# Shorter vector chains: ELU+1 split between the scalar and vector engines, and a reworked Newton reciprocal square root

A Trainium2 kernel in raw Bass, reviewed for correctness before it was run.

## The reference

~~~python
import numpy as np
import jax
import jax.numpy as jnp
def _softmax(x, axis=-1):
    return jax.nn.softmax(x, axis=axis)
def _gelu(x):
    return jax.nn.gelu(x, approximate=True)
def _silu(x):
    return jax.nn.silu(x)
def _sigmoid(x):
    return jax.nn.sigmoid(x)
def _layernorm(x, axis=-1, eps=1e-05):
    m = jnp.mean(x, axis=axis, keepdims=True)
    v = jnp.var(x, axis=axis, keepdims=True)
    return (x - m) / jnp.sqrt(v + eps)
def _scatter_add(tgt, idx, src, axis=0):
    return tgt.at[idx].add(src)
def _segment_sum(src, seg, n):
    return jax.ops.segment_sum(src, seg, n)
kernel_name = 'mk_conv_attn_hybrid_d2_conv_nchw256_r4_91917a'
def setup_inputs(seed: int=0):
    np.random.seed(seed)
    _w = jnp.asarray
    def _rec_inputs():
        import jax
        import jax.numpy as jnp
        _gk = jax.random.key(seed)
        x = 7.22e-05 + 1 * jax.random.normal(jax.random.fold_in(_gk, 1), (32, 64, 32, 32), jnp.float32)
        return x
    x = _rec_inputs()
    def _L0_conv_setup():
        import jax, jax.numpy as jnp
        import numpy as np
        B, C, H, W = (32, 64, 32, 32)
        IC, MC, OC = (16, 16, 64)
        key = jax.random.key(seed)
        k = jax.random.split(key, 7)
        s = 1.0 / np.sqrt(C)
        s2 = 1.0 / np.sqrt(IC * MC)
        return {'x': jax.random.normal(k[0], (B, C, H, W), dtype=jnp.float32), 'info_w': jax.random.uniform(k[1], (IC, C), jnp.float32, -s, s), 'info_b': jax.random.uniform(k[2], (IC,), jnp.float32, -s, s), 'mask_w': jax.random.uniform(k[3], (MC, C), jnp.float32, -s, s), 'mask_b': jax.random.uniform(k[4], (MC,), jnp.float32, -s, s), 'out_w': jax.random.uniform(k[5], (OC, IC * MC), jnp.float32, -s2, s2), 'out_b': jax.random.uniform(k[6], (OC,), jnp.float32, -s2, s2)}
    _L0_conv_all = _L0_conv_setup()
    _L0_conv_in = {k: v for k, v in _L0_conv_all.items() if k in ('info_w', 'info_b', 'mask_w', 'mask_b', 'out_w', 'out_b')}
    del _L0_conv_all
    def _L1_attn_setup():
        import jax, jax.numpy as jnp
        import numpy as np
        NHEAD = 8
        ATT_EPS = 1e-06
        LN_EPS = 1e-05
        def _layernorm(x, g, b):
            mu = jnp.mean(x, axis=-1, keepdims=True)
            var = jnp.mean(jnp.square(x - mu), axis=-1, keepdims=True)
            return (x - mu) * jax.lax.rsqrt(var + LN_EPS) * g + b
        key = jax.random.key(seed)
        ks = jax.random.split(key, 7)
        N, L, C = (4, 4096, 64)
        s = 1.0 / np.sqrt(C)
        return {'x': jax.random.normal(ks[0], (N, L, C), jnp.float32), 'Wq': jax.random.normal(ks[1], (C, C), jnp.float32) * s, 'Wk': jax.random.normal(ks[2], (C, C), jnp.float32) * s, 'Wv': jax.random.normal(ks[3], (C, C), jnp.float32) * s, 'Wm': jax.random.normal(ks[4], (C, C), jnp.float32) * s, 'W1': jax.random.normal(ks[5], (2 * C, 2 * C), jnp.float32) * (1.0 / np.sqrt(2 * C)), 'W2': jax.random.normal(ks[6], (2 * C, C), jnp.float32) * (1.0 / np.sqrt(2 * C)), 'g1': jnp.ones((C,), jnp.float32), 'b1': jnp.zeros((C,), jnp.float32), 'g2': jnp.ones((C,), jnp.float32), 'b2': jnp.zeros((C,), jnp.float32)}
    _L1_attn_all = _L1_attn_setup()
    _L1_attn_in = {k: v for k, v in _L1_attn_all.items() if k in ('Wq', 'Wk', 'Wv', 'Wm', 'W1', 'W2', 'g1', 'b1', 'g2', 'b2')}
    del _L1_attn_all
    def _L1_ffn_setup():
        import jax, jax.numpy as jnp
        import numpy as np
        B, T, D, H, E = (16, 1024, 64, 128, 8)
        key = jax.random.key(seed)
        ks = jax.random.split(key, 5)
        x = jax.random.normal(ks[0], (B, T, D), dtype=jnp.float32)
        gate_w = jax.random.normal(ks[1], (D, E), dtype=jnp.float32) * 0.02
        gate_b = jnp.zeros((E,), dtype=jnp.float32)
        W1 = jax.random.normal(ks[2], (E, D, H), dtype=jnp.float32) * 0.02
        b1 = jnp.zeros((E, H), dtype=jnp.float32)
        W2 = jax.random.normal(ks[3], (E, H, D), dtype=jnp.float32) * 0.02
        b2 = jnp.zeros((E, D), dtype=jnp.float32)
        return {'x': x, 'gate_w': gate_w, 'gate_b': gate_b, 'W1': W1, 'b1': b1, 'W2': W2, 'b2': b2}
    _L1_ffn_all = _L1_ffn_setup()
    _L1_ffn_in = {k: v for k, v in _L1_ffn_all.items() if k in ('gate_w', 'gate_b', 'W1', 'b1', 'W2', 'b2')}
    del _L1_ffn_all
    return {'x': x, 'L0_conv_info_w': _L0_conv_in['info_w'], 'L0_conv_info_b': _L0_conv_in['info_b'], 'L0_conv_mask_w': _L0_conv_in['mask_w'], 'L0_conv_mask_b': _L0_conv_in['mask_b'], 'L0_conv_out_w': _L0_conv_in['out_w'], 'L0_conv_out_b': _L0_conv_in['out_b'], 'L1_attn_Wq': _L1_attn_in['Wq'], 'L1_attn_Wk': _L1_attn_in['Wk'], 'L1_attn_Wv': _L1_attn_in['Wv'], 'L1_attn_Wm': _L1_attn_in['Wm'], 'L1_attn_W1': _L1_attn_in['W1'], 'L1_attn_W2': _L1_attn_in['W2'], 'L1_attn_g1': _L1_attn_in['g1'], 'L1_attn_b1': _L1_attn_in['b1'], 'L1_attn_g2': _L1_attn_in['g2'], 'L1_attn_b2': _L1_attn_in['b2'], 'L1_ffn_gate_w': _L1_ffn_in['gate_w'], 'L1_ffn_gate_b': _L1_ffn_in['gate_b'], 'L1_ffn_W1': _L1_ffn_in['W1'], 'L1_ffn_b1': _L1_ffn_in['b1'], 'L1_ffn_W2': _L1_ffn_in['W2'], 'L1_ffn_b2': _L1_ffn_in['b2']}
def reference(x, L0_conv_info_w, L0_conv_info_b, L0_conv_mask_w, L0_conv_mask_b, L0_conv_out_w, L0_conv_out_b, L1_attn_Wq, L1_attn_Wk, L1_attn_Wv, L1_attn_Wm, L1_attn_W1, L1_attn_W2, L1_attn_g1, L1_attn_b1, L1_attn_g2, L1_attn_b2, L1_ffn_gate_w, L1_ffn_gate_b, L1_ffn_W1, L1_ffn_b1, L1_ffn_W2, L1_ffn_b2):
    import jax
    import jax.numpy as jnp
    def _L0_conv_ref(x, info_w, info_b, mask_w, mask_b, out_w, out_b):
        import jax, jax.numpy as jnp
        import numpy as np
        B, C, H, W = (32, 64, 32, 32)
        IC, MC, OC = (16, 16, 64)
        info = jax.nn.relu(jnp.einsum('ic,bchw->bihw', info_w, x) + info_b[None, :, None, None])
        mask = jax.nn.sigmoid(jnp.einsum('mc,bchw->bmhw', mask_w, x) + mask_b[None, :, None, None])
        expanded = (mask[:, :, None, :, :] * info[:, None, :, :, :]).reshape(x.shape[0], MC * IC, x.shape[2], x.shape[3])
        out = jax.nn.relu(jnp.einsum('oe,behw->bohw', out_w, expanded) + out_b[None, :, None, None])
        return out
    def _L1_attn_ref(x, Wq, Wk, Wv, Wm, W1, W2, g1, b1, g2, b2):
        import jax, jax.numpy as jnp
        import numpy as np
        NHEAD = 8
        ATT_EPS = 1e-06
        LN_EPS = 1e-05
        def _layernorm(x, g, b):
            mu = jnp.mean(x, axis=-1, keepdims=True)
            var = jnp.mean(jnp.square(x - mu), axis=-1, keepdims=True)
            return (x - mu) * jax.lax.rsqrt(var + LN_EPS) * g + b
        N, L, C = x.shape
        H = NHEAD
        D = C // H
        q = (x @ Wq).reshape(N, L, H, D)
        k = (x @ Wk).reshape(N, L, H, D)
        v = (x @ Wv).reshape(N, L, H, D)
        Q = jax.nn.elu(q) + 1.0
        K = jax.nn.elu(k) + 1.0
        v = v / L
        KV = jnp.einsum('nshd,nshv->nhdv', K, v)
        Z = 1.0 / (jnp.einsum('nlhd,nhd->nlh', Q, K.sum(axis=1)) + ATT_EPS)
        msg = jnp.einsum('nlhd,nhdv,nlh->nlhv', Q, KV, Z) * L
        msg = msg.reshape(N, L, C) @ Wm
        msg = _layernorm(msg, g1, b1)
        h = jnp.concatenate([x, msg], axis=-1) @ W1
        h = jax.nn.relu(h) @ W2
        msg = _layernorm(h, g2, b2)
        return x + msg
    def _L1_ffn_ref(x, gate_w, gate_b, W1, b1, W2, b2):
        import jax, jax.numpy as jnp
        import numpy as np
        B, T, D, H, E = (16, 1024, 64, 128, 8)
        Bb, Tt, Dd = x.shape
        Ee = gate_w.shape[1]
        xf = x.reshape(-1, Dd)
        N = xf.shape[0]
        logits = xf @ gate_w + gate_b
        probs = jax.nn.softmax(logits, axis=-1)
        top2_vals, top2_idx = jax.lax.top_k(probs, 2)
        cw = jnp.zeros((N, Ee), dtype=xf.dtype).at[jnp.arange(N)[:, None], top2_idx].add(top2_vals)
        def step(acc, params):
            w1, bb1, w2, bb2, we = params
            h = jax.nn.gelu(xf @ w1 + bb1, approximate=False)
            y = h @ w2 + bb2
            return (acc + we[:, None] * y, None)
        out, _ = jax.lax.scan(step, jnp.zeros_like(xf), (W1, b1, W2, b2, cw.T))
        return out.reshape(Bb, Tt, Dd)
    def _gn(v, G=32, eps=1e-05):
        B_, C_, H_, W_ = v.shape
        g = v.reshape(B_, G, C_ // G, H_, W_)
        m = jnp.mean(g, axis=(2, 3, 4), keepdims=True)
        s = jnp.var(g, axis=(2, 3, 4), keepdims=True)
        return ((g - m) / jnp.sqrt(s + eps)).reshape(v.shape)
    def _ln_c(v, eps=1e-06):
        m = jnp.mean(v, axis=1, keepdims=True)
        s = jnp.var(v, axis=1, keepdims=True)
        return (v - m) / jnp.sqrt(s + eps)
    def _ln_t(v, eps=1e-05):
        m = jnp.mean(v, axis=-1, keepdims=True)
        s = jnp.var(v, axis=-1, keepdims=True)
        return (v - m) / jnp.sqrt(s + eps)
    def _to_tokens(v):
        B_, C_, H_, W_ = v.shape
        return v.reshape(B_, C_, H_ * W_).transpose(0, 2, 1)
    def _from_tokens(t, like):
        B_, C_, H_, W_ = like.shape
        return t.transpose(0, 2, 1).reshape(B_, C_, H_, W_)
    x = x + _L0_conv_ref(_gn(x), L0_conv_info_w, L0_conv_info_b, L0_conv_mask_w, L0_conv_mask_b, L0_conv_out_w, L0_conv_out_b)
    t = _to_tokens(x)
    t = t + _L1_attn_ref(_ln_t(t), L1_attn_Wq, L1_attn_Wk, L1_attn_Wv, L1_attn_Wm, L1_attn_W1, L1_attn_W2, L1_attn_g1, L1_attn_b1, L1_attn_g2, L1_attn_b2)
    t = t + _L1_ffn_ref(_ln_t(t), L1_ffn_gate_w, L1_ffn_gate_b, L1_ffn_W1, L1_ffn_b1, L1_ffn_W2, L1_ffn_b2)
    x = _from_tokens(t, x)
    return x
_drawn_inputs = setup_inputs
def setup_inputs(seed=0):
    import zlib
    import numpy as np
    out = dict(_drawn_inputs(seed))
    spreads = {'L1_attn_g1': (1.0, 0.2),
     'L1_attn_b1': (0.0, 0.1),
     'L1_attn_g2': (1.0, 0.2),
     'L1_attn_b2': (0.0, 0.1),
     'L1_ffn_gate_b': (0.0, 0.8),
     'L1_ffn_b1': (0.0, 0.8),
     'L1_ffn_b2': (0.0, 0.8)}
    factors = {'L0_conv_mask_w': 2.686, 'L1_ffn_gate_w': 6.185, 'L1_ffn_W1': 8.0, 'L1_ffn_W2': 8.0}
    for name, (base, spread) in spreads.items():
        noise = np.random.default_rng([zlib.crc32(name.encode()), seed]).standard_normal(out[name].shape)
        drawn = base * np.exp(spread * noise) if base else spread * noise
        out[name] = jnp.asarray(drawn.astype(out[name].dtype))
    for name, factor in factors.items():
        out[name] = (out[name] * factor).astype(out[name].dtype)
    return out
~~~

## The kernel before

This version passed the check below.

Parts that the change does not touch are left out, as marked.

~~~python
from contextlib import ExitStack
import numpy as np
import concourse.bass as bass
from concourse import mybir
F32 = mybir.dt.float32
F32R = mybir.dt.float32r
I32 = mybir.dt.int32
ALU = mybir.AluOpType
ACT = mybir.ActivationFunctionType
AX_X = mybir.AxisListType.X
P = 128
C = 64
IMGS = 32
T = 1024
PAIRS = IMGS // 2
G = 2
GROUPS = PAIRS // G
CH = 512
NCH = T // CH
TB = T // P
IC = 16
E = 8
HD = 8
HID = 128
EP = E // 2
CH_UNITS = E * NCH
US = G * CH_UNITS
VW = P + 2
LN_EPS = 1e-5
ATT_EPS = 1e-6
LNS = 4
COLS = {}
# ... lines 33 to 40 left out
NW = _at
B_IM, B_OUT, G1, B1, G2, B2, B1E, B2E = 0, 1, 2, 3, 4, 5, 8, 16
NREP = 6
NSEL = 2 * EP
NORMS = 2 * TB
FAR = 1e30
HEADS = P // HD
RSQRT_GUESS = float(0x5F3759DF - 0x400000 - 0x80000000)
SCHEDULE = [
# ... lines 50 to 66 left out
CHAIN_STEPS = 11 * (1 + sum(name.startswith("rstd") for name, _ in SCHEDULE))
ROUTER_STEPS = 13
ROUTER = ("gates", "gate_tokens", "gate_exp", "choose_1", "choose_2", "gate_rows", "weights_1")
FIRST, SECOND = "H", "Y"
BATCH = 2
BATCHES = US // BATCH
ALL = "".join(steps for _, steps in SCHEDULE)
TAIL = "".join(steps for _, steps in SCHEDULE[:[name for name, _ in SCHEDULE].index("first_unit")])
assert ALL.count(FIRST) == ALL.count(SECOND) == BATCHES and TAIL.endswith(SECOND)
assert FIRST + FIRST not in ALL + ALL and SECOND + SECOND not in ALL + ALL
def build(nc, x, wpack, w1e, reps, out):
    xd = x.rearrange("(n two) c t -> n (two c) t", two=2)
    od = out.rearrange("(n two) c t -> n (two c) t", two=2)
    with ExitStack() as ctx:
        def sb(name, shape, dt=F32):
            return ctx.enter_context(nc.sbuf_tensor(name, shape, dt))
        def sem(name):
            return ctx.enter_context(nc.semaphore(name))
        def sems(name):
            return [sem(f"{name}{g}") for g in range(G)]
        W = sb("W", [P, NW])
        X = sb("X", [P, G, T])
        XB = sb("XB", [P, 2, G, T])
        XN = sb("XN", [P, G, T])
        T1 = sb("T1", [P, G, T])
        T2 = sb("T2", [P, G, T])
        BIG = sb("BIG", [P, G, 4, T])
        IM = sb("IM", [P, G, T], F32R)
        XF = sb("XF", [P, 2, G, T])
        CWB = sb("CWB", [P, G, E, T])
        RT = sb("RT", [P, G, 5 * P + NORMS])
        CWR = sb("CWR", [P, G, P])
        gates_hbm = nc.dram_tensor("gates_hbm", (G, 2 * E, T), F32).ap()
        KVM = sb("KVM", [P, G, P])
        KS = sb("KS", [P, G, 2, HEADS])
        SPREAD = sb("SPREAD", [P, P])
        GWZ = sb("GWZ", [P, 3 * 2 * E])
        GB = sb("GB", [P, 1])
        SM = sb("SM", [P, 4, G, NORMS])
        H = sb("H", [P, 2, 2, CH])
        TM = sb("TM", [P, 2, CH])
        WMC = sb("WMC", [P, P])
        W2C = sb("W2C", [P, C])
        W1G = sb("W1G", [P, HID])
        BH = sb("BH", [P, 1])
        BT = sb("BT", [P, 1])
        W1E = sb("W1E", [P, E, HID])
        B2S = sb("B2S", [P, 2, EP])
        REP = sb("REP", [P, NREP, P], F32R)
        ST = sb("ST", [P, G, 32])
        def psum(name, columns):
            return ctx.enter_context(nc.psum_tensor(name, [P, columns], F32))
        R = [psum(f"R{s}", T) for s in range(G)]
        HP = [psum(f"HP{k}", 2 * CH) for k in range(BATCH)]
        FREE = 2 * BATCH
        YP = [HP[k][:, 0:CH] for k in range(BATCH)]
        YR = [R[k // NCH][:, CH * (k % NCH):CH * (k % NCH) + CH] for k in range(FREE)]
# ... lines 124 to 136 left out
        Q = [BIG[:, s, 0, :] for s in range(G)]
        K = [BIG[:, s, 1, :] for s in range(G)]
        V = [BIG[:, s, 2:4, :].rearrange("p a t -> p (a t)")[:, 0:TB * VW].rearrange("p (j c) -> p j c", c=VW)
             for s in range(G)]
        KX = T1[:, :, 0:P]
        KXT = T1[:, :, P:2 * P]
        U = [[BIG[:, s, k, :] for k in range(2)] for s in range(G)]
        RZ = BIG[:, 0, 2, 0:CH]
        LG = BIG[:, 1, 0, 0:T // 4]
        HA = [[BIG[:, s, 2 + k, :] for k in range(2)] for s in range(G)]
        HR = [BIG[:, k // 2, 2 * (k % 2), :].rearrange("p (k t) -> p k t", k=2) for k in range(FREE)]
# ... lines 148 to 160 left out
        gn_done = sem("gn_done")
        im_ps = sem("im_ps")
        im_act = sem("im_act")
        hl_high = sem("hl_high")
        hl_done = sem("hl_done")
        rep_ps = sems("rep_ps")
        ir_done = sems("ir_done")
        prod_done = sems("prod_done")
        oc_ps = sems("oc_ps")
        oc_act = sems("oc_act")
        x1_done = sems("x1_done")
        ln_ps = sems("ln_ps")
        ln_sq = sems("ln_sq")
        ln_stat = sems("ln_stat")
        ln_tok = sems("ln_tok")
        ln_back = sems("ln_back")
        xb_part = sems("xb_part")
        xs_done = sems("xs_done")
        msg_norm = sems("msg_norm")
        qk_ps = sems("qk_ps")
        qk_exp = sems("qk_exp")
        qk_min = sems("qk_min")
        qk_done = sems("qk_done")
        kv_ps = sems("kv_ps")
        kx_done = sems("kx_done")
        ks_done = sems("ks_done")
        kvt_ps = sems("kvt_ps")
        kvt_done = sems("kvt_done")
        kvm_ps = sems("kvm_ps")
        kvm_done = sems("kvm_done")
        den_ps = sem("den_ps")
        den_eps = sem("den_eps")
        rz_ps = sems("rz_ps")
        num_done = sems("num_done")
        h_in = sem("h_in")
        den_done = sem("den_done")
        num_ps = sems("num_ps")
        msg_done = sems("msg_done")
        u_in = sems("u_in")
        h_ps = sems("h_ps")
        h_done = sems("h_done")
        y2_ps = sems("y2_ps")
        y2_done = sems("y2_done")
# ... lines 204 to 230 left out
        PIECES = pieces(range(G))
        BOTH = range(G)
        def nth(n, s, c=None):
            if c is None:
                return (n - 1) * G + s + 1
# ... lines 236 to 238 left out
        LAST = NCH - 1
# ... lines 240 to 295 left out
        def _(sp):
# ... lines 297 to 312 left out
            def parts(a, b, par):
# ... lines 314 to 330 left out
                def spread(s):
                    for signal, experts in ((cw_first[s], slice(0, 2)), (cw_rest[s], slice(2, E))):
                        for k in range(2):
                            rows = gates_hbm[s, E * k:E * k + E, :][experts]
                            sp.dma_start(CWB[img(k), s, experts, :],
                                         rows.unsqueeze(0).broadcast_to([C, experts.stop - experts.start, T]))\
                                .then_inc(signal, 16)
                def last_weights():
                    if exists(a - 1):
# ... lines 340 to 350 left out
        def _(pe):
# ... lines 352 to 354 left out
            mm(YP[0][:, P:P + C], w("w2_t"), w("center")[:, 0:C], start=True, stop=True)
            mm(YP[0][:, P + C:P + C + 1], w("w1"), col(B1), start=True, stop=True).then_inc(prep_pe, 1)
            def parts(a, b, par):
                def group_stats():
                    for s in range(G):
                        pe.wait_ge(gn_stat, nth(a + 1, s))
                        mm(R[s][:, 0:2], w("pairavg"), ST[:, s, 12:14], start=True, stop=True).then_inc(gn_avg, 1)
                def info_mask(s):
                    pe.wait_ge(gn_done, nth(a + 1, s))
# ... lines 364 to 366 left out
                def replicate(n, slots):
# ... lines 368 to 370 left out
                    for s, c in pieces(slots):
# ... lines 372 to 377 left out
                        else:
                            pe.wait_ge(prod_done[s], at(a * 4 + (n + 1) // 3 + n // 3, c))
                        mm(R[s][:, half(c)], REP[:, n, :], IM[:, s, half(c)], start=True, stop=True).then_inc(rep_ps[s], 1)
                def conv_out(slots):
                    for s, c in pieces(slots):
                        pe.wait_ge(prod_done[s], at(a * 4 + 4, c))
                        for h in range(2):
                            for k in range(2):
                                last = mm(R[s][img(k), half(c)], w("ow")[:, C * h:C * h + C],
                                          BIG[:, s, 2 * k + h, half(c)], start=(h == 0), stop=(h == 1))
                        last.then_inc(oc_ps[s], 1)
                def blocks(c):
                    return range(c * TB // NCH, (c + 1) * TB // NCH)
                def tokens(s, c, src):
                    for j in blocks(c):
                        last = nc.tensor.transpose(R[s][:, P * j:P * j + P], src[:, s, P * j:P * j + P], w("ident"))
                    return last
                def centre_1(slots):
                    for s, c in pieces(slots):
                        pe.wait_ge(x1_done[s], at(a + 1, c))
                        by_token(s, c, X, w("center")).then_inc(ln_ps[s], 1)
                def features_1(slots):
                    for s, c in pieces(slots):
                        pe.wait_ge(ln_tok[s], at(a * LNS + 1, c))
                        for j in blocks(c):
                            last = nc.tensor.transpose(R[s][:, P * j:P * j + P], V[s][:, j, 0:P], w("ident"))
                        last.then_inc(ln_back[s], 1)
                def features(k, slots):
                    for s, c in pieces(slots):
                        pe.wait_ge(ln_tok[s], at(a * LNS + k, c))
                        tokens(s, c, T1).then_inc(ln_back[s], 1)
                def query(slots):
                    for s, c in pieces(slots):
                        pe.wait_ge(xb_part[s], at(a + 1, c))
                        mm(R[s][:, half(c)], w("wq"), XN[:, s, half(c)], start=True, stop=True).then_inc(qk_ps[s], 1)
                def by_token(s, c, src, weights):
                    for j in blocks(c):
                        last = mm(R[s][:, P * j:P * j + P], src[:, s, P * j:P * j + P], weights,
                                  start=True, stop=True)
                    return last
                def key(slots):
                    for s, c in pieces(slots):
                        pe.wait_ge(qk_done[s], at(a * 2 + 1, c))
                        by_token(s, c, XN, w("wk")).then_inc(qk_ps[s], 1)
                def key_value(slots):
                    for s in slots:
                        pe.wait_ge(qk_done[s], at(a * 2 + 2, LAST))
                        pe.wait_ge(ones_set[s], a + 1)
                        for j in range(TB):
                            last = mm(R[s][:, 0:VW], K[s][:, P * j:P * j + P], V[s][:, j, :],
                                      start=(j == 0), stop=(j == TB - 1))
                        last.then_inc(kv_ps[s], 1)
                def kv_turn(slots):
                    for s in slots:
                        pe.wait_ge(kx_done[s], a + 1)
                        pe.wait_ge(ks_done[s], a + 1)
                        nc.tensor.transpose(R[s][:, 0:P], KX[:, s, :], w("ident")).then_inc(kvt_ps[s], 1)
                def kv_values(slots):
                    for s in slots:
                        pe.wait_ge(kvt_done[s], a + 1)
                        mm(R[s][:, 0:P], KXT[:, s, :], w("wv"), start=True, stop=True).then_inc(kvm_ps[s], 1)
                def denominator():
                    pe.wait_ge(ks_done[G - 1], a + 1)
                    for i, (s, c) in enumerate(PIECES):
                        last = mm(R[G - 1][32 * i:32 * i + 32, half(LAST)], KS[:, s, :, :].rearrange("p r h -> p (r h)"),
                                  Q[s][:, half(c)], start=True, stop=True)
                    last.then_inc(den_ps, 1)
                def numerator(slots):
                    for s, c in pieces(slots):
                        if c == 0:
                            pe.wait_ge(kvm_done[s], a + 1)
                        if (s, c) == (G - 1, LAST):
                            pe.wait_ge(den_eps, a + 1)
                        mm(R[s][:, half(c)], KVM[:, s, :], Q[s][:, half(c)], start=True, stop=True).then_inc(num_ps[s], 1)
                def attended(slots):
                    if starting(a):
                        pe.wait_ge(h_in, 16 * G * NCH)
                    pe.wait_ge(den_done, a + 1)
                    for s, c in pieces(slots):
                        i = PIECES.index((s, c))
                        rows = slice(32 * i, 32 * i + HEADS)
                        pe.wait_ge(num_done[s], at(a + 1, c))
                        mm(R[s][:, half(c)], SPREAD[rows, :], RZ[rows, :], start=True, stop=True).then_inc(rz_ps[s], 1)
                def message(slots):
                    for s, c in pieces(slots):
                        pe.wait_ge(msg_done[s], at(a + 1, c))
                        by_token(s, c, T2, WMC[:, :]).then_inc(ln_ps[s], 1)
                def hidden(k, slots):
                    for s, c in pieces(slots):
# ... lines 467 to 473 left out
                def hidden_out(slots):
                    for s, c in pieces(slots):
                        pe.wait_ge(h_done[s], at(a * 2 + 2, c))
                        for k in range(2):
                            last = mm(R[s][img(k), half(c)], W2C[:, :], HA[s][k][:, half(c)],
                                      start=True, stop=True)
                        last.then_inc(y2_ps[s], 1)
                def tokens_3(slots):
                    for s, c in pieces(slots):
                        pe.wait_ge(y2_done[s], at(a + 1, c))
                        tokens(s, c, T1).then_inc(ln_ps[s], 1)
                def centre_4(slots):
                    for s, c in pieces(slots):
                        pe.wait_ge(x2_done[s], at(a + 1, c))
                        by_token(s, c, XB[:, par, :, :], w("center")).then_inc(ln_ps[s], 1)
                def gates():
                    for s in range(G):
                        pe.wait_ge(xf_done[s], at(a + 1, LAST))
                    for part in range(2):
                        for s in range(G):
                            for h in range(2):
                                strip = 32 * (2 * s + h)
                                tokens_4 = XF[:, par, s, :].rearrange("p (q r t) -> p r q t", r=4, t=P)[:, 2 * h + part, :, :]
                                last = mm(R[0][strip:strip + 32, 0:T // 4], GWZ[:, 2 * E * (1 - part):2 * E * (3 - part)], tokens_4,
                                          start=(part == 0), stop=(part == 1))
                    last.then_inc(gate_ps, 1)
                def gate_tokens():
                    pe.wait_ge(lg_copied, a + 1)
                    for q in range(2):
                        last = nc.tensor.transpose(R[1][:, CH + P * q:CH + P * q + P], LG[:, P * q:P * q + P], w("ident"))
                    last.then_inc(lgt_ps, 1)
                def gate_rows():
                    pe.wait_ge(cw_done, a + 1)
                    if exists(a + 1):
                        pe.wait_ge(im_act, nth(a + 2, G - 1, LAST))
                    for s in range(G):
                        last = nc.tensor.transpose(R[s][:, 0:P], RT[:, s, 0:P], w("ident"))
                    last.then_inc(cwt_ps, 1)
                def first_layers(m):
                    for u in batch(m):
# ... lines 514 to 522 left out
                        for k in range(2):
                            last = mm(HP[u % BATCH][:, half(k)], W1E[img(k), e, :], XF[img(k), 1 - par, s, half(c)],
                                      start=True, stop=True)
                        last.then_inc(l1_ps, 1)
                def second_layers(m):
                    for u in batch(m):
# ... lines 529 to 535 left out
                        for k in range(2):
                            last = mm(sums_of(b, u)[img(k), :], w("w2e")[:, C * e:C * e + C], activated(b, u)[:, k, :],
                                      start=True, stop=True)
                        last.then_inc(y_ps, 1)
                def expert(step, m):
                    if step == SECOND:
# ... lines 542 to 563 left out
        def _(act):
            f = nc.scalar.activation
            act.wait_ge(w_in, 16)
            f(BT[:, :], col(B_IM), ACT.Copy, scale=0.5).then_inc(act_prep, 1)
            act.wait_ge(r_in, 16)
            f(REP[:, :, :], raw_reps.rearrange("p (n c) -> p n c", c=P), ACT.Copy).then_inc(act_prep, 1)
            act.wait_ge(act_prep, 1)
            def parts(a, b, par):
                def info_mask(s):
                    for c in range(NCH):
                        act.wait_ge(im_ps, nth(a + 1, s, c))
                        info, mask = slice(C * c, C * c + 32), slice(C * c + 32, C * c + 64)
                        f(T1[0:32, s, half(c)], R[s][info, half(c)], ACT.Relu, bias=col(B_IM, info))
                        f(T1[32:64, s, half(c)], R[s][mask, half(c)], ACT.Tanh, bias=BT[mask, :], scale=0.5)\
                            .then_inc(im_act, 1)
                def info(k, slots):
                    for s, c in pieces(slots):
                        act.wait_ge(rep_ps[s], at(a * NREP + 3 * k + 1, c))
                        f(T2[:, s, half(c)], R[s][:, half(c)], ACT.Copy).then_inc(ir_done[s], 1)
                def conv_out(slots):
                    for s, c in pieces(slots):
                        act.wait_ge(oc_ps[s], at(a + 1, c))
                        f(T1[:, s, half(c)], R[s][:, half(c)], ACT.Relu, bias=col(B_OUT), scale=0.5).then_inc(oc_act[s], 1)
                def square(k, slots):
                    for s, c in pieces(slots):
                        act.wait_ge(ln_ps[s], at(a * LNS + k, c))
                        f(T2[:, s, half(c)], R[s][:, half(c)], ACT.Square).then_inc(ln_sq[s], 1)
                def features_1(slots):
                    for s, c in pieces(slots):
                        act.wait_ge(ln_back[s], at(a * LNS + 1, c))
                        f(XN[:, s, half(c)], R[s][:, half(c)], ACT.Copy)
                        if c == 0 and exists(a - 2):
                            act.wait_ge(out_done[s], a * 16 - 16)
                        f(XB[:, par, s, half(c)], R[s][:, half(c)], ACT.Identity, bias=col(B2)).then_inc(xb_part[s], 1)
                def message_norm(slots):
                    for s, c in pieces(slots):
                        act.wait_ge(ln_back[s], at(a * LNS + 2, c))
                        f(U[s][0][C:P, half(c)], R[s][img(0), half(c)], ACT.Copy)
                        f(U[s][1][C:P, half(c)], R[s][img(1), half(c)], ACT.Copy).then_inc(msg_norm[s], 1)
                def features_4(slots):
                    copy_out(ln_back, a * LNS + 4, XF[:, par, :, :], xf_done, slots)
                def copy_out(ready, n, dst, done, slots):
                    for s, c in pieces(slots):
                        act.wait_ge(ready[s], at(n, c))
                        f(dst[:, s, half(c)], R[s][:, half(c)], ACT.Copy).then_inc(done[s], 1)
                def exponential(n, slots):
                    for s, c in pieces(slots):
                        act.wait_ge(qk_ps[s], at(a * 2 + n, c))
                        f(T1[:, s, half(c)], R[s][:, half(c)], ACT.Exp).then_inc(qk_exp[s], 1)
                def kv_turn(slots):
                    for s in slots:
                        act.wait_ge(kvt_ps[s], a + 1)
                        f(KXT[:, s, :], R[s][:, 0:P], ACT.Copy).then_inc(kvt_done[s], 1)
                def numerator(slots):
                    for s, c in pieces(slots):
                        act.wait_ge(num_ps[s], at(a + 1, c))
                        f(T1[:, s, half(c)], R[s][:, half(c)], ACT.Copy).then_inc(num_done[s], 1)
                def hidden(k, slots):
                    for s, c in pieces(slots):
                        act.wait_ge(h_ps[s], at(a * 2 + k + 1, c))
                        f(HA[s][k][:, half(c)], R[s][:, half(c)], ACT.Relu, bias=BH[:, :]).then_inc(h_done[s], 1)
                def gates():
                    if starting(a):
                        act.wait_ge(gb_in, 16 * P // E)
                    act.wait_ge(gate_ps, a + 1)
                    f(LG[:, :], R[0][:, 0:T // 4], ACT.Identity, bias=GB[:, :]).then_inc(lg_copied, 1)
                def exponential_of_gates():
                    act.wait_ge(lg_shifted, nth(a + 1, G - 1))
                    f(gt(1), gt(0), ACT.Exp).then_inc(gate_exp, 1)
                def gelus(m):
                    for u in batch(m):
                        e = unit(u)[1]
                        act.wait_ge(l1_ps, b * US + u + 1)
                        if last_group(b) and u >= FREE:
                            act.wait_ge(y_ps, b * US + u + 1 - FREE)
                        f(activated(b, u).rearrange("p k t -> p (k t)"), HP[u % BATCH][:, :], ACT.Gelu, bias=col(B1E + e))\
                            .then_inc(gelu_done, 1)
# ... lines 641 to 643 left out
                return {
# ... lines 645 to 651 left out
                    **slotwise("hidden_1", lambda slots: hidden(1, slots)),
                    **slotwise("hidden_out", lambda slots: copy_out(y2_ps, a + 1, T1, y2_done, slots)),
                    **slotwise("tokens_3", lambda slots: square(3, slots)), **slotwise("centre_4", lambda slots: square(4, slots)),
                    **slotwise("features_4", features_4),
                    "gates": gates, "gate_exp": exponential_of_gates,
                }, expert
            turns(act, parts)
        @block.gpsimd
        def _(pool):
            def parts(a, b, par):
                def residual(slots):
                    for s in slots:
                        pool.wait_ge(xb_part[s], at(a + 1, LAST))
                        nc.gpsimd.tensor_tensor(XB[:, par, s, :], XB[:, par, s, :], X[:, s, :], ALU.add)\
                            .then_inc(xs_done[s], 1)
                def sums(m):
                    for u in batch(m):
                        s, e, c = unit(u)
                        pool.wait_ge(comb_done, b * US + u + 1)
                        acc = XB[:, 1 - par, s, half(c)]
                        nc.gpsimd.tensor_tensor(acc, TM[:, u % BATCH, :], acc, ALU.add).then_inc(acc_done, 1)
                def expert(step, m):
                    if step == SECOND:
                        sums(m)
                return slotwise("features_1", residual), expert
            turns(pool, parts)
        @block.vector
        def _(dve):
            v = nc.vector
            def prepare():
                dve.wait_ge(w_in, 16)
                v.tensor_scalar(W1G[:, :], w("w1"), col(G1), None, ALU.mult).then_inc(dve_prep, 1)
                dve.wait_ge(prep_pe, 1)
                v.tensor_copy(WMC[:, :], YP[0][:, 0:P]).then_inc(dve_prep, 1)
                v.tensor_copy(W2C[:, :], YP[0][:, P:P + C]).then_inc(dve_prep, 1)
                v.tensor_copy(BH[:, :], YP[0][:, P + C:P + C + 1]).then_inc(dve_prep, 1)
                v.memset(GWZ[:, :], 0.0).then_inc(dve_prep, 1)
                dve.wait_ge(dve_prep, 5)
                v.tensor_copy(GWZ[:, 2 * E:4 * E], w("gw")).then_inc(dve_prep, 1)
                dve.wait_ge(dve_prep, 6)
                v.memset(ST[:, 0, 30:31], 0.0).then_inc(prep_done, 1)
            def parts(a, b, par):
                steps = {chain: 0, router: 0}
                def link(ins, signal=chain, per_group=CHAIN_STEPS):
                    steps[signal] += 1
                    ins.then_inc(signal, 1)
                    dve.wait_ge(signal, a * per_group + steps[signal])
                def router_link(ins):
                    link(ins, router, ROUTER_STEPS)
                def rsqrt(n, slots):
                    span = slice(slots[0], slots[-1] + 1)
                    hz, t, y = (SM[:, k, span, 0:n] for k in (1, 2, 3))
                    link(v.tensor_scalar(y.bitcast(I32), hz.bitcast(I32), -0.5, RSQRT_GUESS, ALU.mult, ALU.add))
                    for _ in range(3):
                        link(v.tensor_tensor(t, y, y, ALU.mult))
                        link(v.tensor_tensor(t, t, hz, ALU.mult))
                        link(v.scalar_tensor_tensor(out=y, in0=t, scalar=-1.5, in1=y, op0=ALU.add, op1=ALU.mult))
                def channel_stats():
                    for s in range(G):
                        dve.wait_ge(x_in[s], a * 16 + 16)
                        for c in range(NCH):
                            ins = v.bn_stats(ST[:, s, 6 * c:6 * c + 6], X[:, s, half(c)])
                        ins.then_inc(gn_part, 1)
                    for s in range(G):
                        dve.wait_ge(gn_part, nth(a + 1, s))
                        v.memset(ST[:, s, 31:32], 0.0)
                        v.bn_aggr(ST[:, s, 12:14], ST[:, s, 0:12]).then_inc(gn_stat, 1)
                    if starting(a):
                        prepare()
                def group_stats():
                    for s in range(G):
                        dve.wait_ge(gn_avg, nth(a + 1, s))
                        dve.wait_ge(gn_stat, nth(a + 1, s))
                        v.tensor_tensor(ST[:, s, 14:15], ST[:, s, 12:13], R[s][:, 0:1], ALU.subtract)\
                            .then_inc(gn_dev, 1)
                    for s in range(G):
                        dve.wait_ge(gn_dev, nth(a + 1, s))
                        v.scalar_tensor_tensor(out=SM[:, 0, s, 0:1], in0=ST[:, s, 14:15], scalar=ST[:, s, 14:15],
                                               in1=R[s][:, 1:2], op0=ALU.mult, op1=ALU.add).then_inc(gn_var, 1)
                    dve.wait_ge(gn_var, nth(a + 1, G - 1))
                    link(v.tensor_scalar(SM[:, 1, :, 0:1], SM[:, 0, :, 0:1], LN_EPS, 0.5, ALU.add, ALU.mult))
                    rsqrt(1, BOTH)
                def group_norm():
                    for s in range(G):
                        if exists(a - 1):
                            dve.wait_ge(u_in[s], a * 32)
                        v.tensor_scalar(XN[:, s, :], X[:, s, :], R[s][:, 0:1], SM[:, 3, s, 0:1],
                                        ALU.subtract, ALU.mult).then_inc(gn_done, 1)
                def info_mask(s):
                    for c in range(NCH):
                        dve.wait_ge(im_act, nth(a + 1, s, c))
                        high = IM[0:C, s, half(c)]
                        v.tensor_copy(high, T1[0:C, s, half(c)]).then_inc(hl_high, 1)
                        dve.wait_ge(hl_high, nth(a + 1, s, c))
                        v.tensor_tensor(IM[C:P, s, half(c)], T1[0:C, s, half(c)], high.bitcast(F32),
                                        ALU.subtract).then_inc(hl_done, 1)
                def product(k, h, slots):
                    for s, c in pieces(slots):
# ... lines 750 to 752 left out
                        v.scalar_tensor_tensor(out=BIG[:, s, 2 * k + h, half(c)], in0=R[s][:, half(c)], scalar=1.0,
                                               in1=T2[:, s, half(c)], op0=ALU.add, op1=ALU.mult)\
                            .then_inc(prod_done[s], 1)
                def conv_out(slots):
                    for s, c in pieces(slots):
                        dve.wait_ge(oc_act[s], at(a + 1, c))
                        v.tensor_tensor(X[:, s, half(c)], X[:, s, half(c)], T1[:, s, half(c)], ALU.add)\
                            .then_inc(x1_done[s], 1)
                        if c == LAST:
# ... lines 762 to 766 left out
                def squares(k, slots):
                    for s, c in pieces(slots):
                        dve.wait_ge(ln_sq[s], at(a * LNS + k, c))
                        v.reduce_sum(SM[:, 0, s, some_norms(c)], norms(T2[:, s, half(c)]), AX_X).then_inc(ln_stat[s], 1)
                def rstd(k, slots):
                    span = slice(slots[0], slots[-1] + 1)
                    for s in slots:
                        dve.wait_ge(ln_stat[s], at(a * LNS + k, LAST))
                    link(v.tensor_scalar(SM[:, 1, span, :], SM[:, 0, span, :], 0.5 / C, 0.5 * LN_EPS,
                                         ALU.mult, ALU.add))
                    rsqrt(NORMS, slots)
                def scale_values(s):
                    for c in range(NCH):
                        v.tensor_tensor(V[s][:, token_blocks(c), 0:P].rearrange("p j (k c) -> p j k c", c=C),
                                        R[s][:, half(c)].rearrange("p (j k c) -> p j k c", k=2, c=C),
                                        SM[:, 3, s, some_norms(c)].rearrange("p (j k) -> p j k", k=2).unsqueeze(3)
                                        .broadcast_to([P, TB // NCH, 2, C]), ALU.mult).then_inc(ln_tok[s], 1)
                def scale(s):
                    for c in range(NCH):
                        v.tensor_tensor(norms(T1[:, s, half(c)]), norms(R[s][:, half(c)]),
                                        SM[:, 3, s, some_norms(c)].unsqueeze(2)
                                        .broadcast_to([P, NORMS // NCH, C]), ALU.mult).then_inc(ln_tok[s], 1)
                def elu_plus_one(n, dst, slots):
                    for s, c in pieces(slots):
                        dve.wait_ge(qk_exp[s], at(a * 2 + n, c))
                        v.tensor_scalar(T1[:, s, half(c)], T1[:, s, half(c)], 1.0, None, ALU.min).then_inc(qk_min[s], 1)
                    for s, c in pieces(slots):
                        dve.wait_ge(qk_min[s], at(a * 2 + n, c))
                        v.scalar_tensor_tensor(out=dst[s][:, half(c)], in0=R[s][:, half(c)], scalar=0.0, in1=T1[:, s, half(c)],
                                               op0=ALU.max, op1=ALU.add).then_inc(qk_done[s], 1)
                def key_value(slots):
                    for s in slots:
                        dve.wait_ge(kv_ps[s], a + 1)
                        v.tensor_copy(KX[:, s, :], R[s][:, 0:P]).then_inc(kx_done[s], 1)
                        v.tensor_scalar(KS[:, s, :, :], w("headmask").rearrange("p (h d) -> p h d", d=HD)[:, :, 0]
                                        .unsqueeze(1).broadcast_to([P, 2, HEADS]), R[s][:, P:P + 1], None, ALU.mult)\
                            .then_inc(ks_done[s], 1)
                def kv_values(slots):
                    for s in slots:
                        dve.wait_ge(kvm_ps[s], a + 1)
                        v.tensor_tensor(KVM[:, s, :], R[s][:, 0:P], w("headmask"), ALU.mult).then_inc(kvm_done[s], 1)
                def denominator():
                    dve.wait_ge(den_ps, a + 1)
                    v.tensor_scalar(RZ[:, :], R[G - 1][:, half(LAST)], ATT_EPS, None, ALU.add).then_inc(den_eps, 1)
                    dve.wait_ge(den_eps, a + 1)
                    v.reciprocal(RZ[:, :], RZ[:, :]).then_inc(den_done, 1)
                def attended(slots):
                    for s, c in pieces(slots):
                        dve.wait_ge(rz_ps[s], at(a + 1, c))
                        v.tensor_tensor(T2[:, s, half(c)], R[s][:, half(c)], T1[:, s, half(c)], ALU.mult)\
                            .then_inc(msg_done[s], 1)
                def features_3(slots):
                    for s, c in pieces(slots):
# ... lines 820 to 822 left out
                        v.scalar_tensor_tensor(out=XB[:, par, s, half(c)], in0=R[s][:, half(c)], scalar=col(G2),
                                               in1=XB[:, par, s, half(c)], op0=ALU.mult, op1=ALU.add)\
                            .then_inc(x2_done[s], 1)
                best = RT[:, :, 5 * P:5 * P + NORMS]
                def per_token(t):
                    return t.unsqueeze(3).broadcast_to([P, G, 2 * TB, E])
                def first_largest(values, chosen):
                    router_link(v.scalar_tensor_tensor(out=chosen, in0=values, scalar=0.0, op0=ALU.is_equal, op1=ALU.mult,
                                                in1=w("rank").unsqueeze(1).broadcast_to([P, G, P])))
                    router_link(v.reduce_max(best, rows(chosen), AX_X))
# ... lines 833 to 851 left out
                def choose_2():
# ... lines 853 to 859 left out
                    for s in range(G):
                        for k in range(2):
                            ins = v.tensor_tensor(
# ... lines 863 to 865 left out
                                .broadcast_to([P, TB, E]), ALU.mult)
                    ins.then_inc(cw_done, 1)
                def gate_rows():
                    assert steps[router] == ROUTER_STEPS
                    dve.wait_ge(cwt_ps, a + 1)
                    for s in range(G):
                        if exists(a - 1):
                            dve.wait_ge(cw_out, a * 16 * G)
                        ins = v.tensor_copy(CWR[:, s, :], R[s][:, 0:P])
                    ins.then_inc(cwt_done, 1)
                def combine(m):
                    for u in batch(m):
# ... lines 878 to 885 left out
                        v.scalar_tensor_tensor(out=TM[:, u % BATCH, :], in0=sums_of(b, u), scalar=B2S[:, e % 2, e // 2:e // 2 + 1],
                                               in1=CWB[:, s, e, half(c)], op0=ALU.add, op1=ALU.mult).then_inc(comb_done, 1)
                def expert(step, m):
                    if step == SECOND:
# ... lines 890 to 908 left out
def kernel(**inputs):
# ... lines 910 to 947 left out
    put("gb", np.broadcast_to(np.tile(f("L1_ffn_gate_b"), 2 * TB), (P, 2 * TB * E)))
    put("rank", np.broadcast_to(np.tile(np.arange(E, 0, -1, dtype=np.float32), 2 * TB), (P, 2 * TB * E)))
# ... lines 950 to 968 left out
    aps = [nc.dram_tensor(n, a.shape, F32, kind="ExternalInput").ap() for n, a in arrays.items()]
    out = nc.dram_tensor("out", (IMGS, C, T), F32, kind="ExternalOutput").ap()
# ... lines 971 to 974 left out
~~~

## The change

The change shortens two dependent chains on the vector engine. ELU+1 becomes `min(max(q, 0) + 1, exp(q))`: the vector engine builds the clipped linear part in `T2` straight from PSUM while the scalar engine writes the exponential to `T1`, and one SBUF-only minimum joins them. The key projection can then reuse the PSUM half once both reads are done, without waiting for the joined result. The reciprocal square root carries `hy = hz * y` alongside `y`, so each Newton step has two dependent links instead of three.

~~~diff
--- before.py
+++ after.py
@@ -178,9 +178,9 @@
         xs_done = sems("xs_done")
         msg_norm = sems("msg_norm")
         qk_ps = sems("qk_ps")
         qk_exp = sems("qk_exp")
-        qk_min = sems("qk_min")
+        qk_clip = sems("qk_clip")
         qk_done = sems("qk_done")
         kv_ps = sems("kv_ps")
         kx_done = sems("kx_done")
         ks_done = sems("ks_done")
@@ -416,9 +416,10 @@
                                   start=True, stop=True)
                     return last
                 def key(slots):
                     for s, c in pieces(slots):
-                        pe.wait_ge(qk_done[s], at(a * 2 + 1, c))
+                        pe.wait_ge(qk_exp[s], at(a * 2 + 1, c))
+                        pe.wait_ge(qk_clip[s], at(a * 2 + 1, c))
                         by_token(s, c, XN, w("wk")).then_inc(qk_ps[s], 1)
                 def key_value(slots):
                     for s in slots:
                         pe.wait_ge(qk_done[s], at(a * 2 + 2, LAST))
@@ -608,8 +609,10 @@
                         f(dst[:, s, half(c)], R[s][:, half(c)], ACT.Copy).then_inc(done[s], 1)
                 def exponential(n, slots):
                     for s, c in pieces(slots):
                         act.wait_ge(qk_ps[s], at(a * 2 + n, c))
+                        if n == 2:
+                            act.wait_ge(qk_done[s], at(a * 2 + 1, c))
                         f(T1[:, s, half(c)], R[s][:, half(c)], ACT.Exp).then_inc(qk_exp[s], 1)
                 def kv_turn(slots):
                     for s in slots:
                         act.wait_ge(kvt_ps[s], a + 1)
@@ -691,21 +694,25 @@
                 dve.wait_ge(dve_prep, 6)
                 v.memset(ST[:, 0, 30:31], 0.0).then_inc(prep_done, 1)
             def parts(a, b, par):
                 steps = {chain: 0, router: 0}
-                def link(ins, signal=chain, per_group=CHAIN_STEPS):
+                def count(ins, signal=chain):
                     steps[signal] += 1
                     ins.then_inc(signal, 1)
+                def link(ins, signal=chain, per_group=CHAIN_STEPS):
+                    count(ins, signal)
                     dve.wait_ge(signal, a * per_group + steps[signal])
                 def router_link(ins):
                     link(ins, router, ROUTER_STEPS)
                 def rsqrt(n, slots):
                     span = slice(slots[0], slots[-1] + 1)
-                    hz, t, y = (SM[:, k, span, 0:n] for k in (1, 2, 3))
+                    hy, hz, t, y = (SM[:, k, span, 0:n] for k in range(4))
                     link(v.tensor_scalar(y.bitcast(I32), hz.bitcast(I32), -0.5, RSQRT_GUESS, ALU.mult, ALU.add))
-                    for _ in range(3):
-                        link(v.tensor_tensor(t, y, y, ALU.mult))
-                        link(v.tensor_tensor(t, t, hz, ALU.mult))
+                    link(v.tensor_tensor(hy, hz, y, ALU.mult))
+                    for last in (False, False, True):
+                        link(v.tensor_tensor(t, hy, y, ALU.mult))
+                        if not last:
+                            count(v.scalar_tensor_tensor(out=hy, in0=t, scalar=-1.5, in1=hy, op0=ALU.add, op1=ALU.mult))
                         link(v.scalar_tensor_tensor(out=y, in0=t, scalar=-1.5, in1=y, op0=ALU.add, op1=ALU.mult))
                 def channel_stats():
                     for s in range(G):
                         dve.wait_ge(x_in[s], a * 16 + 16)
@@ -787,14 +794,14 @@
                                         SM[:, 3, s, some_norms(c)].unsqueeze(2)
                                         .broadcast_to([P, NORMS // NCH, C]), ALU.mult).then_inc(ln_tok[s], 1)
                 def elu_plus_one(n, dst, slots):
                     for s, c in pieces(slots):
+                        dve.wait_ge(qk_ps[s], at(a * 2 + n, c))
+                        v.tensor_scalar(T2[:, s, half(c)], R[s][:, half(c)], 0.0, 1.0, ALU.max, ALU.add).then_inc(qk_clip[s], 1)
+                    for s, c in pieces(slots):
                         dve.wait_ge(qk_exp[s], at(a * 2 + n, c))
-                        v.tensor_scalar(T1[:, s, half(c)], T1[:, s, half(c)], 1.0, None, ALU.min).then_inc(qk_min[s], 1)
-                    for s, c in pieces(slots):
-                        dve.wait_ge(qk_min[s], at(a * 2 + n, c))
-                        v.scalar_tensor_tensor(out=dst[s][:, half(c)], in0=R[s][:, half(c)], scalar=0.0, in1=T1[:, s, half(c)],
-                                               op0=ALU.max, op1=ALU.add).then_inc(qk_done[s], 1)
+                        dve.wait_ge(qk_clip[s], at(a * 2 + n, c))
+                        v.tensor_tensor(dst[s][:, half(c)], T2[:, s, half(c)], T1[:, s, half(c)], ALU.min).then_inc(qk_done[s], 1)
                 def key_value(slots):
                     for s in slots:
                         dve.wait_ge(kv_ps[s], a + 1)
                         v.tensor_copy(KX[:, s, :], R[s][:, 0:P]).then_inc(kx_done[s], 1)
~~~

## The check

The check is the build for the chip, then a run in the instruction-level simulator with its race detector on. The run must end, and the outputs must be finite and agree with the reference within bounds. The ways it can end:

A. it passes
B. a data race: two accesses to the same memory (SBUF, PSUM or DRAM) that nothing orders, a PSUM bank conflict among them
C. a semaphore race: a wait that different increments can meet, or an increment or clear that is not ordered with a wait and can change what the wait sees
D. deadlock or hang: instructions wait on each other for ever, whether the build finds the cycle, the simulator stops, or the run times out
E. NaN or inf turns up in an output or on the way
F. wrong values: finite, but they differ from the reference by more than the check allows
G. a read of memory that was never written or still holds another tile's data, or an access out of bounds
H. the build refuses the kernel: no space, an operand or instruction that the hardware rules do not allow, or a check of the builder such as low-precision accumulation
I. the chip stops the program with an error

## The review, before the run

**PSUM half `R[s][:, half(c)]` during query and key (least trusted).** `R[s]` is 1024 fp32 columns, so each half is exactly one 2 KiB bank.
- The matmul signals `qk_ps`. Two engines then start from that same value.
- ACT runs `f(T1[:, s, half(c)], R[s][:, half(c)], ACT.Exp)` after `act.wait_ge(qk_ps[s], at(a * 2 + n, c))`.
- DVE runs `v.tensor_scalar(T2[:, s, half(c)], R[s][:, half(c)], 0.0, 1.0, ALU.max, ALU.add)` after `dve.wait_ge(qk_ps[s], at(a * 2 + n, c))`.
- Nothing orders one read against the other. For n = 2, ACT's extra wait is on `qk_done` of n = 1, which says nothing about the clip of n = 2.
- Both read 128 partitions of the same 512 columns. At 0.83 ns per element on ACT and about 1.04 on DVE, each read takes over 400 ns, so they overlap for most of their length.

The Trainium skill's PSUM page says that ScalarE and VectorE must not access one bank and quadrant together. It counts read against read as a collision and reports wrong data for the readers. The old code was safe: DVE's PSUM read waited on `qk_min`, which followed `qk_exp`, so ACT had finished. In the visible steps every other bank goes from one engine to the next through a semaphore: `square` then `scale`, `info` then `product`, `den_eps` before the last `numerator`. This is the one place where two engines are released onto a bank together.

**PE overwriting that bank.** `key` waits for both `qk_exp` and `qk_clip` of n = 1, so both reads have ended. `key_value` waits for `qk_done` of n = 2, which follows both reads of n = 2. Safe.

**T1.** Exp of n = 2 overwrites what the minimum of n = 1 reads. `act.wait_ge(qk_done[s], at(a * 2 + 1, c))` orders it. `KX` reuses T1 only after `kv_ps`, which follows `qk_done` of n = 2. Safe.

**T2.** The earlier ACT write (`square(1)`) is covered by `ln_sq`, and DVE's `reduce_sum` by the `ln_stat` wait in `rstd`. The clip of n = 2 overwrites what the minimum of n = 1 read. `key` no longer waits for `qk_done`, so the clip's wait on `qk_ps` does not order them. A read followed by a later write on one in-order engine should hold, but this is a second, weaker doubt. The later `attended` write is ordered through `kv_ps` and its successors.

**Q and K.** `denominator` and `numerator` on PE come after `key_value`, which waited for the last `qk_done`. Safe.

**Counts.** Per group and slot, `qk_ps`, `qk_exp`, `qk_clip` and `qk_done` each get 2 × NCH = 4 increments, each from a single engine. The `a * 2 + n` indices match. No wait can be met early by another producer.

**Deadlock.** The minimum of n = 1 needs only exp and clip of n = 1. Key needs those same two. Exp of n = 2 needs the minimum of n = 1, which DVE issues before its n = 2 step. There is no cycle.

**rsqrt.** The steps are 1 guess + 1 `hy` + 3 `t` + 2 `hy` + 3 `y` = 10, plus the caller's link = 11. This still matches `CHAIN_STEPS`. The uncounted-wait `hy` update and the following `y` update read `t` and write different slices, and the wait after `y` requires both increments. `hy` takes `SM[:, 0]`, whose variance was already consumed by a linked instruction. The sign flips three times from a negative guess, as before.

**Numerics.** For q > 0, exp(q) ≥ q + 1; for q ≤ 0 the clipped part is 1 and exp(q) ≤ 1. The minimum is therefore ELU + 1 in both cases. Activations are layer-normalised, so exp does not overflow. Carrying `hy` adds a few roundings.

**Shapes and rules.** The clip takes one PSUM input and immediates. The minimum takes two SBUF inputs that both start at partition 0. All tiles of the two are fp32. No new buffer is allocated, and `qk_clip` replaces `qk_min`.

The forecast rests on whether the detector counts two unordered reads of one PSUM bank as a conflict, as the chip does.

A 0.37, B 0.54, C 0.02, D 0.02, E 0.01, F 0.02, G 0.01, H 0.01, I 0.00

Forecast: B

## The result

The version failed with a data race.

~~~text
PsumBankConflict: PSUM bank conflict (core 0): Activation READ(R0) and the earlier DVE READ(R0) both use PSUM bank 0, partitions 0-31, and nothing orders them: the earlier instruction is DVE instruction #82 and engine Activation is only synchronized with DVE instructions through #81. Two engines may not access one 2048-byte PSUM bank within the same 32-partition quadrant at the same time, reads included and whether or not their bytes overlap (here partitions 0-127 on DVE and 0-127 on Activation): the bank is one single-ported RAM per partition and the hardware does not arbitrate. On trn2 the NEFF runs to completion and NRT reports TRAINIUM_NC_ERROR_TYPE_PSUM_COLLISION (NRT_EXEC_COMPLETED_WITH_ERR, code 1004), a colliding read can return corrupted data and a colliding Activation or DVE write is mostly dropped; measured for every pairing of a PE write, an Activation read or write and a DVE read or write in one block, clean across quadrants and across banks. Order the two with a semaphore wait, or put them on different banks. (neuron-cc's scheduler fences such pairs, in a pass concourse does not run; Tile serializes the accesses to each PSUM bank.)
Prior Instruction I-7429 : DVE TensorScalarPtr wait:S[qk_ps0]>=1 out=[dt.float32@T2_set:[[2048, 128], [1, 512]]] in=[dt.float32@R0_set:[[1024, 128], [1, 512]], 0, 1] op0=AluOpType.max reverse0=False op1=AluOpType.add reverse1=False apply_transpose=False is_tensor_scalar_addr=False is_scalar_tensor_tensor=False is_tensor_tensor_scan=False negate_second_output=False  update:S[qk_clip0]++1
Current Instruction I-4948 : ACT Activation wait:S[qk_ps0]>=1 out=[dt.float32@T1_set:[[2048, 128], [1, 512]]] in=[dt.float32@R0_set:[[1024, 128], [1, 512]], 0, 1, 0] func=ActivationFunctionType.Exp  update:S[qk_exp0]++1
~~~

## The repair

A later version passed the same check. Against the failing version:

~~~diff
--- before.py
+++ after.py
@@ -411,19 +411,18 @@
                         pe.wait_ge(xb_part[s], at(a + 1, c))
                         mm(R[s][:, half(c)], w("wq"), XN[:, s, half(c)], start=True, stop=True).then_inc(qk_ps[s], 1)
                 def by_token(s, c, src, weights):
                     for j in blocks(c):
                         last = mm(R[s][:, P * j:P * j + P], src[:, s, P * j:P * j + P], weights,
                                   start=True, stop=True)
                     return last
                 def key(slots):
                     for s, c in pieces(slots):
-                        pe.wait_ge(qk_exp[s], at(a * 2 + 1, c))
                         pe.wait_ge(qk_clip[s], at(a * 2 + 1, c))
                         by_token(s, c, XN, w("wk")).then_inc(qk_ps[s], 1)
                 def key_value(slots):
                     for s in slots:
                         pe.wait_ge(qk_done[s], at(a * 2 + 2, LAST))
                         pe.wait_ge(ones_set[s], a + 1)
                         for j in range(TB):
                             last = mm(R[s][:, 0:VW], K[s][:, P * j:P * j + P], V[s][:, j, :],
                                       start=(j == 0), stop=(j == TB - 1))
@@ -789,22 +788,21 @@
                                         SM[:, 3, s, some_norms(c)].rearrange("p (j k) -> p j k", k=2).unsqueeze(3)
                                         .broadcast_to([P, TB // NCH, 2, C]), ALU.mult).then_inc(ln_tok[s], 1)
                 def scale(s):
                     for c in range(NCH):
                         v.tensor_tensor(norms(T1[:, s, half(c)]), norms(R[s][:, half(c)]),
                                         SM[:, 3, s, some_norms(c)].unsqueeze(2)
                                         .broadcast_to([P, NORMS // NCH, C]), ALU.mult).then_inc(ln_tok[s], 1)
                 def elu_plus_one(n, dst, slots):
                     for s, c in pieces(slots):
-                        dve.wait_ge(qk_ps[s], at(a * 2 + n, c))
+                        dve.wait_ge(qk_exp[s], at(a * 2 + n, c))
                         v.tensor_scalar(T2[:, s, half(c)], R[s][:, half(c)], 0.0, 1.0, ALU.max, ALU.add).then_inc(qk_clip[s], 1)
                     for s, c in pieces(slots):
-                        dve.wait_ge(qk_exp[s], at(a * 2 + n, c))
                         dve.wait_ge(qk_clip[s], at(a * 2 + n, c))
                         v.tensor_tensor(dst[s][:, half(c)], T2[:, s, half(c)], T1[:, s, half(c)], ALU.min).then_inc(qk_done[s], 1)
                 def key_value(slots):
                     for s in slots:
                         dve.wait_ge(kv_ps[s], a + 1)
                         v.tensor_copy(KX[:, s, :], R[s][:, 0:P]).then_inc(kx_done[s], 1)
                         v.tensor_scalar(KS[:, s, :, :], w("headmask").rearrange("p (h d) -> p h d", d=HD)[:, :, 0]
                                         .unsqueeze(1).broadcast_to([P, 2, HEADS]), R[s][:, P:P + 1], None, ALU.mult)\
                             .then_inc(ks_done[s], 1)
~~~

## Which parts matter

Each of these was run through the same check:

- only the part of the repair at lines 420 to 420 (from `pe.wait_ge(qk_exp[s], at(a * 2 + 1, c))`) of the failing version: failed with a data race, as before
- only the part of the repair at lines 798 to 801 (from `dve.wait_ge(qk_ps[s], at(a * 2 + n, c))`) of the failing version: passed the check

## Why

The fault is the pair of waits that release two engines onto one PSUM bank. In `exponential`, ACT runs `act.wait_ge(qk_ps[s], at(a * 2 + n, c))` and then reads `R[s][:, half(c)]` for the `ACT.Exp`. In the new `elu_plus_one`, DVE runs `dve.wait_ge(qk_ps[s], at(a * 2 + n, c))` and then reads the same `R[s][:, half(c)]` for the clip into `T2`.

Each half is 512 fp32 columns, or 2048 bytes, which is one whole bank. Both instructions cover partitions 0-127.

The tool's message shows this pair directly. DVE I-7429 and ACT I-4948 carry the same wait, `S[qk_ps0]>=1`, and both read `R0_set` with `[1, 512]`. The value 1 is the first increment of `qk_ps0`, which comes from `query`, so the report is about the query pass of the first group. One matmul's increment frees both readers. ACT has no wait that covers DVE instruction #82 (the clip), hence "only synchronized with DVE instructions through #81".

The version before the change did not have this pair. DVE's only PSUM read in the old `elu_plus_one` waited on `qk_min`. That semaphore followed the in-place minimum on `T1`, and the minimum waited on `qk_exp`, so ACT's read had ended. The change moved DVE's PSUM read to the front of its chain and lost that order.

The key pass (n = 2) has the same shape. ACT's added `act.wait_ge(qk_done[s], at(a * 2 + 1, c))` refers to the query's minimum, not to the key's clip. The run stopped at its first report, so the key pair was not reported separately.

The runs of parts decide what cures it. The hunk at lines 798 to 801 alone passes. It makes the clip wait on `qk_exp` instead of `qk_ps`. ACT increments `qk_exp` when the exponential completes, so DVE's read now starts after ACT's read of that bank has ended. The matmul is still covered, because ACT itself waited on `qk_ps`.

The same hunk drops the `qk_exp` wait before the minimum. That only removes a wait the clip of the same piece has already made. The two lines were not run apart, but removing a wait cannot add order, so the line at 798 must be the cure.

This is a real ordering and does not merely silence the check. What is given up is the overlap of exp and clip on one piece. DVE may still clip one half while ACT reads the other, since those are different banks.

The hunk at line 420 is tidying. With the clip following the exponential, `qk_clip` implies `qk_exp` in `key`. Alone it still fails with a data race. By the code it would also take away the wait that keeps the key matmul off the bank while ACT is reading it.

The `rsqrt` rework, the `count` helper and `CHAIN_STEPS` stand unchanged in the passing version and play no part.

One thing is left: the reuse of `T2` between the query and key passes. In the passing version the key's clip waits on `qk_exp` of n = 2, which waits on `qk_done` of n = 1. That reuse is therefore ordered by semaphore there, and the failing version stopped earlier.

## On a chip

Yes, if the two reads overlap in time, which is likely since one increment frees both. The Trainium skill's page "PSUM — Partial Sum Buffer" reports that a ScalarE read against a VectorE read of one bank and quadrant raised `PSUM_COLLISION` on every measured execute, with status 1004 and mostly wrong data for the readers. This kernel itself was not run on a chip.

## The review in hindsight

The review was right, and for the right cause. The deciding step set the two `qk_ps` waits side by side, concluded "Nothing orders one read against the other", and noted that each half of `R[s]` is exactly one bank. It also ruled out the one wait that might look like an order, the added `qk_done` wait, because that refers to n = 1.

Comparing with the old code, where DVE's PSUM read came behind `qk_exp` and `qk_min`, showed that the change itself had removed the order.

One weakness is the closing hedge on "whether the detector counts two unordered reads of one PSUM bank as a conflict", which left 0.37 on a pass. The page it had already cited counts reads against reads, and no line of code offered a rescue.

The run neither confirmed nor refuted the second doubt, about `T2`.

## What to carry to other kernels

When a change lets two engines start from the same producer's semaphore, check whether both touch the same PSUM bank and 32-partition quadrant. Two reads from different engines conflict there just as a read and a write do. When a dependent chain is split for overlap, list which orders the old chain gave for free and restore each one that guarded a bank or a reused buffer. Waiting on the other reader's completion, as the clip's wait on `qk_exp` does here, orders that pair of reads, and it leaves overlap across different banks.
